# A change to a kernel

A Trainium2 kernel in raw Bass. Each change is traced through the code before it is run; then its result is given, and at the end why.

## The inputs

From the reference program:

~~~python
kernel_name = 'mk_adj_ffn_d1_adj_r2_957d17'
_drawn_inputs = setup_inputs
def setup_inputs(seed: int=0):
    np.random.seed(seed)
    _w = jnp.asarray
    def _rec_inputs():
        import jax
        import jax.numpy as jnp
        _gk = jax.random.key(seed)
        x = -0.0002928 + 1 * jax.random.normal(jax.random.fold_in(_gk, 1), (4096, 256), jnp.float32)
        _a = jax.random.bernoulli(jax.random.fold_in(_gk, 2), 0.000488281, (4096, 4096))
        _a = jnp.logical_or(_a, jnp.swapaxes(_a, -1, -2))
        _a = jnp.logical_or(_a, jnp.eye(4096, dtype=bool))
        _af = _a.astype(jnp.float32)
        _af = _af * jax.random.uniform(jax.random.fold_in(_gk, 3), (4096, 4096), jnp.float32, 0.05, 5.41998)
        adj = _af
        return (x, adj)
    x, adj = _rec_inputs()
    def _L0_gnn_setup():
        import jax, jax.numpy as jnp
        import numpy as np
        N = 4096
        D = 256
        EPS = 1e-12
        key = jax.random.key(seed)
        k1, k2 = jax.random.split(key)
        cur = jax.random.normal(k1, (N, D), dtype=jnp.float32)
        incidence_m = jax.random.normal(k2, (N, N), dtype=jnp.float32)
        return {'cur': cur, 'incidence_m': incidence_m}
    _L0_gnn_all = _L0_gnn_setup()
    _L0_gnn_in = {k: v for k, v in _L0_gnn_all.items() if k in ()}
    del _L0_gnn_all
    def _L0_ffn_setup():
        import jax, jax.numpy as jnp
        import numpy as np
        D_MODEL = 256
        DFF = 1024
        E = 8
        K = 2
        B, N = (2, 1024)
        key = jax.random.key(seed)
        ks = jax.random.split(key, 6)
        x = jax.random.normal(ks[0], (B, N, D_MODEL), dtype=jnp.float32)
        router_w = jax.random.normal(ks[1], (E, D_MODEL), dtype=jnp.float32) * 0.01
        lim1 = float(np.sqrt(6.0 / (D_MODEL + DFF)))
        w1_all = jax.random.uniform(ks[2], (E, DFF, D_MODEL), minval=-lim1, maxval=lim1, dtype=jnp.float32)
        w2_all = jax.random.uniform(ks[3], (E, D_MODEL, DFF), minval=-lim1, maxval=lim1, dtype=jnp.float32)
        b1_all = jax.random.normal(ks[4], (E, DFF), dtype=jnp.float32) * 0.01
        b2_all = jax.random.normal(ks[5], (E, D_MODEL), dtype=jnp.float32) * 0.01
        return {'x': x, 'router_w': router_w, 'w1_all': w1_all, 'b1_all': b1_all, 'w2_all': w2_all, 'b2_all': b2_all}
    _L0_ffn_all = _L0_ffn_setup()
    _L0_ffn_in = {k: v for k, v in _L0_ffn_all.items() if k in ('router_w', 'w1_all', 'b1_all', 'w2_all', 'b2_all')}
    del _L0_ffn_all
    return {'x': x, 'adj': adj, 'L0_ffn_router_w': _L0_ffn_in['router_w'], 'L0_ffn_w1_all': _L0_ffn_in['w1_all'], 'L0_ffn_b1_all': _L0_ffn_in['b1_all'], 'L0_ffn_w2_all': _L0_ffn_in['w2_all'], 'L0_ffn_b2_all': _L0_ffn_in['b2_all']}
def setup_inputs(seed=0):
    import zlib
    import numpy as np
    out = dict(_drawn_inputs(seed))
    spreads = {}
    factors = {'L0_ffn_b1_all': 8.0, 'L0_ffn_b2_all': 8.0}
    for name, (base, spread) in spreads.items():
        noise = np.random.default_rng([zlib.crc32(name.encode()), seed]).standard_normal(out[name].shape)
        drawn = base * np.exp(spread * noise) if base else spread * noise
        out[name] = jnp.asarray(drawn.astype(out[name].dtype))
    for name, factor in factors.items():
        out[name] = (out[name] * factor).astype(out[name].dtype)
    return out
~~~

## The kernel

This version passes the check below. Parts that the changes do not touch are left out, as marked.

~~~python
from contextlib import ExitStack
import concourse.bass as bass
from concourse import mybir
P = 128
F32 = mybir.dt.float32
F16 = mybir.dt.float16
BF16 = mybir.dt.bfloat16
I32 = mybir.dt.int32
ALU = mybir.AluOpType
ACT = mybir.ActivationFunctionType
AX = mybir.AxisListType.X
N, D, DFF, E, K = 4096, 256, 1024, 8, 2
NT = N // P
NPAIR = NT // 2
NQ = NT // 4
UJ = NT // 2
UNIT = UJ * P
DC = D // P
FC = DFF // P
EPS = 1e-5
LNG = 4
LNT = NT // LNG
TT = 256
# ... lines 24 to 36 left out
CUR_UP, ADJ_UP, W_UP, H_UP = 2.0 ** 8, 2.0 ** 4, 2.0 ** 8, 2.0 ** 4
W_LOADED = 2 * 16
CONSTS = 12
SX = 264
def moe_gnn_kernel(nc, x, adj_u, w_all, b1_t, b2_r, rw_t, out):
    with ExitStack() as ctx:
# ... lines 43 to 53 left out
        xall = Wf[:, 0:2 * NT * D].bitcast(F32).rearrange("p (t d) -> p t d", t=NT)
        upper = Wf[:, HE * EW:E * EW]
        adj_sb = upper[:, 0:4 * 2 * UNIT].bitcast(F32).rearrange("p (k n) -> p k n", k=4)
# ... lines 57 to 62 left out
        mu = [parts[2 * b:2 * b + 2] for b in range(4)]
        high = [parts[8 + 2 * b:10 + 2 * b] for b in range(2)]
# ... lines 65 to 67 left out
        R = sb("R", [P, NT * SX + NT * D], F16)
        ch = R[:, 0:NT * SX].rearrange("p (t d) -> p t d", t=NT)
        cl = R[:, NT * SX:].rearrange("p (t d) -> p t d", t=NT)
# ... lines 71 to 82 left out
        assert at <= NT * (SX + D)
# ... lines 84 to 96 left out
        mask_sums = sb("mask_sums", [P, 2, SX])
# ... lines 98 to 105 left out
        stats = sb("stats", [P, NT, 6])
        mv = sb("mv", [P, NT, 2])
        rstd = sb("rstd", [P, NT])
        shift = sb("shift", [P, NT])
        var = sb("var", [P, NT])
        root = sb("root", [P, NT])
        newton = sb("newton", [P, NT])
        cnt = sb("cnt", [P, 2])
# ... lines 114 to 153 left out
        ti = sb("ti", [1, TILES])
        past, pj = (a[0:1, 0:(TILES - EARLY) * E].rearrange("p (t e) -> p t e", e=E) for a in (
            num[:, :, :].rearrange("p u d -> p (u d)"), mask_sums[:, :, :].rearrange("p u d -> p (u d)")))
        te = sb("te", [1, TILES])
        tr = sb("tr", [1, TILES])
        tile_expert = sb("tile_expert", [1, TILES], I32)
        tile_row = sb("tile_row", [1, TILES], I32)
        listed = sb("listed", [P, TILES, SUB, 2], I32)
        mark = sb("mark", [P, HE])
        tok = [sb(f"tok{b}", [P, SUB], I32) for b in range(2)]
        dest = [sb(f"dest{b}", [P, SUB], I32) for b in range(2)]
        gate = [sb(f"gate{b}", [P, SUB]) for b in range(2)]
# ... lines 166 to 171 stand in the diff
        early_xT = PS[:, 7, :].bitcast(F16)
        logits = PS[:, 6, 0:4 * E].rearrange("p (u e) -> p u e", u=4)
        rank = PS[:, 6, 4 * E:8 * E]
        rank_u = rank.rearrange("p (u e) -> p u e", u=4)
        total = PS[:, 6, 8 * E:9 * E]
        h1 = [PS[:, q, :] for q in range(4)]
        yp = [PS[:, 4, :], PS[:, 5, :]]
        last_yp = [PS[:, 4, :], PS[:, 6, :]]
        xT = [PS[:, 6, :].bitcast(F16), PS[:, 7, :].bitcast(F16)]
        adj_in = [sem(f"adj_in{k}") for k in range(4)]
        x_all_in = [sem(f"x_all_in{g}") for g in range(LNG)]
        x_in = sem("x_in")
# ... lines 184 to 195 left out
        stats_ready = sem("stats_ready")
        ln_ready = [sem(f"ln_ready{g}") for g in range(LNG)]
        ch_ready = sem("ch_ready")
        cl_ready = sem("cl_ready")
        high_ready = sem("high_ready")
        positive_ready = sem("positive_ready")
        mask_ready = sem("mask_ready")
        low_ready = sem("low_ready")
        scaled_ready = sem("scaled_ready")
        u_ready = sem("u_ready")
        mask_done = sem("mask_done")
        low_done = sem("low_done")
        acc_done = sem("acc_done")
        cnt_ready = sem("cnt_ready")
        cnt_log_ready = sem("cnt_log_ready")
        cnt_root_ready = sem("cnt_root_ready")
        diag_ready = sem("diag_ready")
        spread_ready = sem("spread_ready")
        scale_row_ready = sem("scale_row_ready")
        hscale_ready = sem("hscale_ready")
        mask_sums_ready = sem("mask_sums_ready")
# ... lines 217 to 219 left out
        x_var_ready = sem("x_var_ready")
        x_log_ready = sem("x_log_ready")
        x_root_ready = sem("x_root_ready")
# ... lines 223 to 249 left out
        def wait(eng, s, value):
            if isinstance(value, int) and value <= 0:
                return
            eng.wait_ge(s, value)
        def waits_apart(eng, *pairs):
            pairs = [(s, v if isinstance(v, int) else eng.to_reg(v)) for s, v in pairs]
            if not all(isinstance(v, int) for _, v in pairs):
# ... lines 257 to 259 left out
        def split_parts(c):
            v, half = c % 2, c // 2 % 2
            if c >= HE * NCH:
                return stage_h[:, v, :], stage_l[:, v, :]
            return tuple(W_mats[:, 2 * (c // NCH) + half, h, v * CH:(v + 1) * CH] for h in range(2))
        def chunks_of(t):
            return [t] if t < 4 else [4, 5] if t == 4 else [t + 1] if t < NT - 1 else []
        block = ctx.enter_context(nc.Block())
        @block.sync
        def _(sp):
            def load_unit(n):
                sp.dma_start(adj_sb[:, n % 4, :], adj_u[n // 4, n % 4]).then_inc(adj_in[n % 4], 16)
            def load_x(p):
                u = 2 * (p % 2)
                sp.dma_start(x1t[:, u:u + 2, :], x[2 * p * P:2 * (p + 1) * P, :].rearrange("(u p) d -> p u d", u=2)
                             ).then_inc(x_in, 16)
            def load_w(c):
                sp.dma_start(stage[:, c % 2, :], w_all[:, c * CH:(c + 1) * CH]).then_inc(wchunk_in[c % 2], 16)
            def store_rows(p):
                u = 2 * (p % 2)
                rows = slice(2 * p * P, 2 * (p + 1) * P)
                sp.wait_ge(rows_low_ready, p + 1)
                sp.dma_start(xn_rows[rows, :].rearrange("(u p) d -> p u d", u=2),
                             xnt_hl[:, :, :]).then_inc(rows_out, 16)
                sp.dma_start(out[rows, :].rearrange("(u p) d -> p u d", u=2),
                             x1t[:, u:u + 2, :]).then_inc(rows_out, 16)
            x_v = x.rearrange("(t p) d -> p t d", p=P)
            for g in range(LNG):
                sp.dma_start(xall[:, g * LNT:(g + 1) * LNT, :],
                             x_v[:, g * LNT:(g + 1) * LNT, :]).then_inc(x_all_in[g], 16)
# ... lines 290 to 292 left out
            sp.dma_start(rw[:, :, :], rw_t).then_inc(small_in, 16)
            sp.dma_start(b1[:, :], b1_t).then_inc(small_in, 16)
            sp.dma_start(b2[:, :, :], b2_r.to_broadcast([P, E, D])).then_inc(small_in, 16)
            load_x(0)
            sp.wait_ge(x_in, 16)
# ... lines 298 to 300 left out
            sp.wait_ge(pads_ready, 3)
            for s in range(SUB):
                rows = slice(N + s * P, N + (s + 1) * P)
                sp.dma_start(out[rows, :], zero).then_inc(pads_out, 16)
                sp.dma_start(xn_rows[rows, :], zero.bitcast(F16)).then_inc(pads_out, 16)
            def store_split(c):
                to = w_split.rearrange("p e (m h n) -> p (e m) h n", m=2, h=2)
                i, v = c // 2 - 2 * HE, c % 2
                for h, part in enumerate((stage_h, stage_l)):
                    sp.dma_start(to[:, i, h, v * CH:(v + 1) * CH], part[:, v, :]).then_inc(wsplit_out[v], 16)
            def load_expert(e):
                for v in range(2):
                    sp.wait_ge(wsplit_out[v], 32 * (NCH // 2) * (e - HE + 1))
                if e >= 4:
                    sp.wait_ge(w_in[e % 2], W_LOADED * (e // 2 + e % 2))
                for half in range(2):
                    part = slice(half * EW // 2, (half + 1) * EW // 2)
                    sp.dma_start(W[:, e, part], w_split[:, e - HE, part]).then_inc(w_in[e % 2], 16)
            def load_list(m, b):
                j = 2 * m + b
                row = sp.value_load(tile_row[0:1, bass.ds(j, 1)], min_val=0, max_val=ROWS - TT)
                wait(sp, listed_in[b], 16 * m)
                sp.dma_start(listed[:, bass.ds(j, 1), :, :].rearrange("p a s w -> p (a s w)"),
                             table[bass.ds(row, TT), :].rearrange("(p s) w -> p (s w)", s=SUB)
                             ).then_inc(listed_in[b], 16)
            for t in range(NT):
                for h in range(2):
                    if t < NT - 2:
                        sp.wait_ge(low_ready, 2 * t + h + 1)
                        load_unit(2 * t + h + 4)
                if t % 2 and t >= 3:
                    p = (t - 3) // 2
                    store_rows(p)
                    if p + 2 < NPAIR:
                        sp.wait_ge(rows_out, 32 * (p + 1))
                        load_x(p + 2)
                for c in chunks_of(t):
                    sp.wait_ge(wlow_ready, c + 1)
                    if c >= HE * NCH:
                        store_split(c)
                    if c + 2 < NT:
                        load_w(c + 2)
                if t == NT - 2:
                    sp.wait_ge(tiles_ready, 2)
                    sp.wait_ge(table_put, 16 * (8 * EQ + 1))
                    for j in range(EARLY):
                        load_list(j // 2, j % 2)
            for b in range(2):
                sp.wait_ge(w_in[b], W_LOADED * (b + 1))
            sp.wait_ge(low_ready, 2 * NT)
# ... lines 351 to 357 stand in the diff
            sp.wait_ge(tiles_ready, 4)
            sp.wait_ge(table_put, 16 * (8 * NQ + 1))
            with sp.Fori(EARLY // 2, LAST) as m:
                load_list(m, 0)
                load_list(m, 1)
            load_list(LAST, 0)
            sp.wait_ge(y_put, 16 * SUB * TILES)
        @block.gpsimd
        def _(pool):
            pool.memset(ident[:, :], 0.0).then_inc(consts, 1)
            pool.memset(tri[:, :], 1.0).then_inc(consts, 1)
            pool.memset(ones[:, :], 1.0).then_inc(consts, 1)
            pool.memset(ch[:, :, D:D + 2], CUR_UP).then_inc(consts, 1)
# ... lines 371 to 373 left out
            pool.affine_select(out=tri[:, :], in_=tri[:, :], compare_op=ALU.is_gt, fill=0.0,
# ... lines 375 to 400 left out
            def gather(m, b):
                j = 2 * m + b
                waits_apart(pool, (tok_ready, j + 1), (xt_ready, j - 1))
                if isinstance(j, int) and j < 2:
                    pool.wait_ge(rows_out, 32 * 2 * EQ)
                    pool.wait_ge(wsplit_out[b], 32 * (E - HE) * NCH // 2)
                if isinstance(j, int) and j == EARLY:
                    pool.wait_ge(rows_out, 32 * NPAIR)
                    pool.wait_ge(pads_out, 16 * 2 * SUB)
                early = isinstance(j, int) and j < EARLY
# ... lines 411 to 414 left out
            def put(m, b):
                j = 2 * m + b
                waits_apart(pool, (y_ready, j + 1))
                for s in range(SUB):
                    if isinstance(m, int) and m == LAST:
# ... lines 420 to 436 left out
            scatter(EQ + 1)
            gather(2, 1)
            put(0, 1)
            step(3)
            with pool.Fori(4, LAST) as m:
                step(m)
            put(LAST - 2, 0)
            gather(LAST, 0)
            put(LAST - 2, 1)
            put(LAST - 1, 0)
            put(LAST - 1, 1)
            put(LAST, 0)
# ... lines 449 to 468 stand in the diff
                act.wait_ge(adj_in[n % 4], 16 * (n // 4 + 1))
                wait(act, acc_done, t - 3)
                act.activation(mu[t % 4][h].bitcast(BF16), adj_sb[:, n % 4, :], ACT.Relu).then_inc(positive_ready, 1)
            def make_mask(t, h):
                act.wait_ge(positive_ready, 2 * t + h + 1)
                act.activation(mu[t % 4][h], mu[t % 4][h].bitcast(BF16), ACT.Sign).then_inc(mask_ready, 1)
            def make_high(t, h):
# ... lines 476 to 502 stand in the diff
                if c < HE * NCH:
                    act.wait_ge(cl_ready, LNG)
                elif c >= HE * NCH + 2:
                    act.wait_ge(wsplit_out[c % 2], 32 * ((c - HE * NCH) // 2))
                act.activation(split_parts(c)[0], stage[:, c % 2, :], ACT.Copy, scale=W_UP).then_inc(whigh_ready, 1)
            def var_root(p):
                act.wait_ge(var_ready, p + 1)
                act.activation(root2[:, :], var2[:, :], ACT.Ln).then_inc(var_log_ready, 1)
                act.wait_ge(var_log_ready, p + 1)
                act.activation(root2[:, :], root2[:, :], ACT.Exp, scale=-0.5).then_inc(var_root_ready, 1)
            def rows_high(p):
                act.wait_ge(xn_ready, p + 1)
                wait(act, rows_out, 32 * p)
                act.activation(xnt_hl[:, :, 0:D], xnt[:, :, :], ACT.Copy, scale=CUR_UP).then_inc(rows_high_ready, 1)
            def copy_turned(p):
                act.wait_ge(turn_ready, p + 1)
                wait(act, logits_ready, p)
                act.activation(xnT[:, :], turned, ACT.Copy).then_inc(xnT_ready, 1)
            def exps(q):
# ... lines 522 to 545 stand in the diff
                    exps((t - 6) // 4)
# ... lines 547 to 552 stand in the diff
                if t + 1 < NT:
                    positive(t + 1, 1)
                if t % 2 and t >= 3:
                    copy_turned((t - 3) // 2)
                scale_mask_sums(t)
                if t + 1 < NT:
                    make_mask(t + 1, 1)
                if t % 2 == 0 and t >= 2:
                    var_root((t - 2) // 2)
                for c in chunks_of(t):
                    weight_high(c)
            def hidden(m, b):
                j = 2 * m + b
                e = act.value_load(tile_expert[0:1, bass.ds(j, 1)], min_val=0, max_val=E - 1)
                for q in range(4):
                    wait(act, h1_ready, 4 * j + q + 1)
                    wait(act, hl_ready, 4 * j + q - 3)
                    for f in range(2 * q, 2 * q + 2):
                        ins = act.activation(h32[:, f * TT:(f + 1) * TT],
                                             h1[q][:, (f % 2) * TT:(f % 2 + 1) * TT], ACT.Relu,
                                             scale=H_UP / (W_UP * CUR_UP), bias=b1[:, bass.ds(e * FC + f, 1)])
                    ins.then_inc(relu_ready, 1)
            def x_parts(m, b):
# ... lines 576 to 578 left out
                act.activation(xs[b], early_xT if isinstance(j, int) and j < EARLY else xT[b],
                               ACT.Copy).then_inc(xs_ready, 1)
            act.wait_ge(small_in, 48)
            act.activation(b1[:, :], b1[:, :], ACT.Copy, scale=H_UP).then_inc(b1_ready, 1)
# ... lines 583 to 609 left out
        def _(dve):
            steps = [0]
            def count_step(ins):
                steps[0] += 1
                ins.then_inc(dve_step, 1)
            def then(ins):
                count_step(ins)
# ... lines 617 to 621 left out
            dve.tensor_scalar(pads[:, :, 0], pads[:, :, 0], TT - 1, N, ALU.bitwise_and,
                              ALU.bitwise_or).then_inc(pads_ready, 1)
            dve.memset(pads[:, :, 1], 0).then_inc(pads_ready, 1)
            for b in range(2):
                count_step(dve.memset(scan[b][:, 0:4], 0.0))
            count_step(dve.memset(until[:, 0:4], float(EARLY)))
            count_step(dve.memset(taken[:, E:E + 1], 0.0))
            then(dve.tensor_copy(count[:, :], base[:, :]))
            def newton_step(y, v, a, y0, scale=1.0):
                then(dve.scalar_tensor_tensor(a, y0, -0.5 * scale, y0, ALU.mult, ALU.mult))
                then(dve.tensor_tensor(a, a, v, ALU.mult))
                return dve.scalar_tensor_tensor(y, a, 1.5, y0, ALU.add, ALU.mult)
            def group_stats(g):
# ... lines 635 to 648 stand in the diff
                                         ALU.mult).then_inc(stats_ready, 1)
            def make_low(t, h):
                n = 2 * t + h
                dve.wait_ge(high_ready, n + 1)
                wait(dve, low_done, t - 1)
                if t < 2:
# ... lines 655 to 676 stand in the diff
                w_high, w_low = split_parts(c)
                dve.scalar_tensor_tensor(w_low, stage[:, c % 2, :], W_UP, w_high, ALU.mult,
                                         ALU.subtract).then_inc(wlow_ready, 1)
            def residual(t):
                b, p = t % 2, t // 2
                dve.wait_ge(acc_done, t + 1)
                dve.wait_ge(mask_sums_ready, t + 1)
                if t == 0:
                    dve.wait_ge(pads_out, 16 * 2 * SUB)
                dve.tensor_tensor(num[:, b, 0:D + 1], acc[b][:, 0:D + 1], mask_sums[:, b, 0:D + 1],
                                  ALU.add).then_inc(num_ready, 1)
                dve.wait_ge(num_ready, t + 1)
                then(dve.reciprocal(rec[:, b:b + 1], num[:, b, D:D + 1]))
                dve.wait_ge(x_in, 16 * (p + 1))
                then(dve.scalar_tensor_tensor(x1t[:, t % 4, :], num[:, b, 0:D], rec[:, b:b + 1],
                                              x1t[:, t % 4, :], ALU.mult, ALU.add))
                count_step(dve.bn_stats(st2[:, b, :], x1t[:, t % 4, :]))
# ... lines 694 to 699 left out
            def norm_rows(p):
# ... lines 701 to 704 left out
                for u in range(2):
                    ins = dve.tensor_scalar(xnt[:, u, :], x1t[:, 2 * (p % 2) + u, :], mv2[:, u, 0:1],
                                            rs2[:, u:u + 1], ALU.subtract, ALU.mult)
                ins.then_inc(xn_ready, 1)
            def rows_low(p):
                dve.wait_ge(rows_high_ready, p + 1)
                dve.scalar_tensor_tensor(xnt_hl[:, :, D:2 * D], xnt[:, :, :], CUR_UP, xnt_hl[:, :, 0:D],
# ... lines 712 to 741 left out
            def list_places(q):
                dve.wait_ge(rank_ready, q + 1)
                then(dve.tensor_tensor(pos[:, :, :], rank_u, count[:, :].unsqueeze(1).to_broadcast([P, 4, E]),
                                       ALU.add))
                then(dve.tensor_tensor(count[:, :], count[:, :], total, ALU.add))
                then(dve.tensor_tensor(place[:, :, :, :], oh[:, :, :, :],
                                       pos[:, :, :].unsqueeze(1).to_broadcast([P, 2, 4, E]), ALU.mult))
                dve.wait_ge(table_put, 128 * q + 16)
                dve.tensor_copy(entry_gate, gates[:, :, :])
                then(dve.tensor_scalar(entry[:, :, :, 0], entry[:, :, :, 0], 4 * P, None, ALU.add))
                with nc.allow_low_precision(reason="row numbers are whole and below 2^24"):
                    dve.tensor_reduce(slots[:, :, :], place[:, :, :, :], AX, ALU.add).then_inc(slots_ready, 1)
# ... lines 754 to 762 stand in the diff
                ins.then_inc(ln_ready[g], 1)
            ends = scan[1][:, 4:4 + E]
            def run_ends():
                a, b = scan
                then(dve.tensor_tensor(b[:, 4:4 + E], a[:, 4:4 + E], a[:, 3:3 + E], ALU.add))
                then(dve.tensor_tensor(a[:, 4:4 + E], b[:, 4:4 + E], b[:, 2:2 + E], ALU.add))
                then(dve.tensor_tensor(b[:, 4:4 + E], a[:, 4:4 + E], a[:, 0:E], ALU.add))
            def find_tiles(tiles, n, past, pj, rows):
                def row_b(a):
                    return a.unsqueeze(1).to_broadcast([1, n, E])
                then(dve.tensor_tensor(past, ti[:, tiles].unsqueeze(2).to_broadcast([1, n, E]),
                                       row_b(ends[0:1, :]), ALU.is_ge))
                then(dve.tensor_tensor(pj, past, row_b(jump[0:1, :]), ALU.mult))
                then(dve.tensor_reduce(te[:, tiles], past, AX, ALU.add))
                then(dve.tensor_reduce(tr[:, tiles], pj, AX, ALU.add))
                dve.tensor_scalar(tile_expert[:, tiles], te[:, tiles], float(E - 1), None, ALU.min
                                  ).then_inc(tiles_ready, 1)
                dve.tensor_tensor(tile_row[:, tiles], rows[:, tiles], tr[:, tiles], ALU.add).then_inc(tiles_ready, 1)
            def early_tiles():
# ... lines 782 to 791 left out
                find_tiles(slice(0, EARLY), EARLY, early_past[:, :, :], early_jump[:, :, :], row0)
                dve.wait_ge(tiles_ready, 2)
                then(dve.tensor_scalar(row0[:, :], ti[:, :], taken[0:1, 0:1], float(TT), ALU.add, ALU.mult))
            def late_tiles():
# ... lines 796 to 802 left out
                find_tiles(slice(EARLY, TILES), TILES - EARLY, past, pj, row0)
# ... lines 804 to 809 left out
            def h_parts(m, b):
                j = 2 * m + b
                wait(dve, yp_ready, j - 1)
                for q in range(4):
                    s = slice(q * 512, (q + 1) * 512)
# ... lines 815 to 818 left out
            def outputs(m, b, banks=None):
# ... lines 820 to 837 left out
                bank = early_yp if isinstance(j, int) and j < EARLY else yp[b]
                dve.scalar_tensor_tensor(y32[b], bank.rearrange("p (s d) -> p s d", s=SUB),
                                         1 / (H_UP * W_UP), b2[:, bass.ds(e, 1), :].to_broadcast([P, SUB, D]),
                                         ALU.mult, ALU.add).then_inc(y_step, 1)
                dve.wait_ge(y_step, 2 * (j + 1))
                for s in range(SUB):
                    ins = dve.tensor_scalar(y_out[b][:, s, :], y32[b][:, s, :], gate[b][:, s:s + 1], None, ALU.mult)
                ins.then_inc(y_ready, 1)
            def step(m, b, more_tokens=True):
                if more_tokens:
                    tokens(m + 1, b)
                h_parts(m, b)
# ... lines 850 to 872 stand in the diff
                    first_choice((t - 6) // 4)
                if t % 4 == 3 and t >= 7:
                    second_choice((t - 7) // 4)
# ... lines 876 to 883 stand in the diff
                    add_mask(t, h)
                for h in range(2):
                    add_high(t, h)
                if t % 2 == 0 and t >= 2:
                    norm_rows((t - 2) // 2)
                if t % 4 == 1 and t >= 5:
                    less_max((t - 5) // 4)
                for c in chunks_of(t):
                    weight_low(c)
                if t == NT - 3:
                    early_tiles()
                if t == NT - 1:
                    tokens(0, 0)
                    tokens(0, 1)
            residual(NT - 1)
# ... lines 899 to 926 left out
                step(m, 1)
            step(LAST - 1, 0)
            step(LAST - 1, 1, more_tokens=False)
            step(LAST, 0, more_tokens=False)
            outputs(LAST, 0, banks=last_yp)
        @block.tensor
        def _(pe):
            warm_in = ch[:, 0:2, 0:D]
            def warm(count):
                for _ in range(count):
                    pe.matmul(turned, ident16[:, :], warm_in, start=True, stop=True)
            pe.wait_ge(consts, CONSTS)
# ... lines 939 to 953 stand in the diff
                wait(pe, high_ready, 2 * t + h + 1)
                if h == 0:
                    wait(pe, num_ready, t - 1)
                for jj in range(UJ):
                    jt = h * UJ + jj
                    pe.matmul(o, high[r % 2][h][:, jj * P:(jj + 1) * P], ch[:, jt, 0:D + 1],
                              start=(jt == 0), stop=False)
            def low_pass(q, r, h):
                t, o = 4 * q + r, acc[r % 2][:, 0:D + 1]
                wait(pe, low_ready, 2 * t + h + 1)
                for jj in range(UJ):
                    ins = pe.matmul(o, low[r % 2][h][:, jj * P:(jj + 1) * P], ch[:, h * UJ + jj, 0:D + 1],
                                    start=False, stop=False)
                if h == 1:
                    ins.then_inc(low_done, 1)
# ... lines 969 to 984 stand in the diff
                wait(pe, xnT_ready, pair)
                for u in range(2):
                    for c in range(DC):
                        s = slice(c * P, (c + 1) * P)
                        ins = pe.transpose(turned[:, u * D + c * P:u * D + (c + 1) * P], xnt[:, u, s],
                                           ident[:, :])
                ins.then_inc(turn_ready, 1)
            def router(pair, at, quad):
                wait(pe, xnT_ready, pair + 1)
                if at == 0:
                    wait(pe, z_ready, quad)
                if isinstance(pair, int) and pair == 0:
                    pe.wait_ge(small_in, 48)
                for u in range(2):
                    for c in range(DC):
                        ins = pe.matmul(logits[:, 2 * at + u, :], xnT[:, u * D + c * P:u * D + (c + 1) * P],
                                        rw[:, c, :], start=(c == 0), stop=(c == DC - 1))
                ins.then_inc(logits_ready, 1)
            def ranks(quad):
                wait(pe, sel_ready, quad + 1)
                sel_f = sel[:, :, :].rearrange("p u e -> p (u e)")
                pe.matmul(rank, tri[:, :], sel_f, start=True, stop=False)
                for d in range(1, 4):
                    pe.matmul(rank[:, d * E:4 * E], ones[:, :], sel_f[:, 0:(4 - d) * E], start=False, stop=(d == 3))
                for u in range(4):
                    ins = pe.matmul(total, ones[:, :], sel[:, u, :], start=(u == 0), stop=(u == 3))
                ins.then_inc(rank_ready, 1)
            def period(q, r):
                first = isinstance(q, int) and q == 0
                if first and r == 0:
                    for h in range(2):
                        pe.wait_ge(ch_ready, 2 * h + 2)
# ... lines 1017 to 1030 stand in the diff
                if r == 3:
                    turn(2 * q)
                high_pass(q, r, 0)
                spread_scales(q, r)
                high_pass(q, r, 1)
                if r == 1 and not first:
                    router(2 * q - 1, 1, q - 1)
                if r == 3:
                    router(2 * q, 0, q)
                low_pass(q, r, 0)
                low_pass(q, r, 1)
            def body(q):
                for r in range(4):
# ... lines 1044 to 1051 left out
            def hidden(m, b, between=None):
# ... lines 1053 to 1057 left out
                for q in range(4):
                    if isinstance(j, int) and j == 0:
                        pe.wait_ge(*((num_ready, NT - 1 + q) if q < 2 else (mask_sums_ready, NT - 3 + q)))
# ... lines 1061 to 1063 left out
                    for f in range(2 * q, 2 * q + 2):
                        o = h1[q][:, (f % 2) * TT:(f % 2 + 1) * TT]
                        for c in range(DC):
# ... lines 1067 to 1071 left out
                            ins = pe.matmul(o, w1l, x_high, start=False, stop=(c == DC - 1))
                    ins.then_inc(h1_ready, 1)
            def x_turn(m, b):
                j = 2 * m + b
                wait(pe, xg_in[b], 16 * SUB * (m + 1))
                early = isinstance(j, int) and j < EARLY
                bank = early_xT if early else xT[b]
                wait(pe, xs_ready, j if early else j - 1)
                for h in range(2):
                    for s in range(SUB):
                        for c in range(DC):
                            at = h * DC * TT + c * TT + s * P
                            ins = pe.transpose(bank[:, at:at + P],
                                               xg[b][:, s, h * D + c * P:h * D + (c + 1) * P], ident16[:, :])
                ins.then_inc(xt_ready, 1)
            def second(m, b, banks=None):
                j = 2 * m + b
                e = pe.value_load(tile_expert[0:1, bass.ds(j, 1)], min_val=0, max_val=E - 1)
                early = isinstance(j, int) and j < EARLY
                bank = early_yp if early else yp[b]
                wait(pe, y_ready, j if early else j - 1)
                for s in range(SUB):
                    for f in range(FC):
                        if s == 0 and f % 2 == 0:
                            wait(pe, hl_ready, 4 * j + f // 2 + 1)
                        fs = slice(f * TT + s * P, f * TT + (s + 1) * P)
# ... lines 1098 to 1101 left out
                        ins = pe.matmul(o, hh[b][:, fs], w2l, start=False, stop=(f == FC - 1))
                    if banks or s == SUB - 1:
                        ins.then_inc(yp_ready, 1)
            def step(m, b, more=True):
# ... lines 1106 to 1108 left out
                if not (isinstance(m, int) and 2 * m + b == 0):
# ... lines 1110 to 1132 left out
def kernel(x, adj, L0_ffn_router_w, L0_ffn_w1_all, L0_ffn_b1_all, L0_ffn_w2_all, L0_ffn_b2_all):
# ... lines 1134 to 1138 left out
    adj_u = c(a(adj).reshape(NPAIR, 2, P, 2, UJ, P).transpose(0, 1, 3, 5, 4, 2)).reshape(NPAIR, 4, P, UNIT)
# ... lines 1140 to 1156 left out
~~~

## The check

Each version is built for the chip and then run in the instruction-level simulator with its race detector on. The run must end, and the outputs must be finite and agree with the reference within bounds. A version can fail by a data race, a semaphore race, a deadlock, NaN or inf, wrong values, a read of memory that it has not written, or a refusal by the build. The simulator fills memory that was never written with NaN and refuses most reads of bytes that still belong to an earlier tile.

## Change 1, to the kernel above

~~~diff
--- before.py
+++ after.py
@@ -166,6 +166,7 @@
         PS = ctx.enter_context(nc.psum_tensor("PS", [P, 8, 512], F32))
         acc = [PS[:, u, :] for u in range(2)]
         macc = [PS[:, 2 + u, :] for u in range(2)]
+        macc0 = PS[:, 7, :]
         turned = PS[:, 4, :]
         spread = PS[:, 5, 0:P]
         early_yp = PS[:, 5, :]
@@ -351,7 +352,7 @@
             load_expert(HE)
             load_expert(HE + 1)
             sp.wait_ge(acc_done, NT)
-            sp.wait_ge(u_ready, 2 * NT)
+            sp.wait_ge(u_ready, 2 * (NT - 1))
             for e in range(HE + 2, E):
                 load_expert(e)
             store_rows(NPAIR - 1)
@@ -449,20 +450,21 @@
         @block.scalar
         def _(act):
             def norm(g):
-                act.wait_ge(stats_ready, g // 2 + 1)
                 for t in range(g * LNT, (g + 1) * LNT):
                     ins = act.activation(xall[:, t, :], xall[:, t, :], ACT.Identity, bias=shift[:, t:t + 1],
                                          scale=rstd[:, t:t + 1])
                 ins.then_inc(ln_ready[g], 1)
             def cur_high(g):
-                act.wait_ge(ln_ready[g], 1)
-                sl = slice(g * LNT, (g + 1) * LNT)
-                act.activation(ch[:, sl, 0:D], xall[:, sl, :], ACT.Copy).then_inc(ch_ready, 1)
-            def x_root(half):
-                tiles = slice(2 * half * LNT, 2 * (half + 1) * LNT)
-                act.wait_ge(x_var_ready, half + 1)
+                act.wait_ge(stats_ready, g + 1)
+                for t in range(g * LNT, (g + 1) * LNT):
+                    ins = act.activation(ch[:, t, 0:D], xall[:, t, :], ACT.Identity, bias=shift[:, t:t + 1],
+                                         scale=rstd[:, t:t + 1])
+                ins.then_inc(ch_ready, 1)
+            def x_root(g):
+                tiles = slice(g * LNT, (g + 1) * LNT)
+                act.wait_ge(x_var_ready, g + 1)
                 act.activation(root[:, tiles], var[:, tiles], ACT.Ln).then_inc(x_log_ready, 1)
-                act.wait_ge(x_log_ready, half + 1)
+                act.wait_ge(x_log_ready, g + 1)
                 act.activation(root[:, tiles], root[:, tiles], ACT.Exp, scale=-0.5).then_inc(x_root_ready, 1)
             def positive(t, h):
                 n = 2 * t + h
@@ -476,27 +478,32 @@
                 n = 2 * t + h
                 act.wait_ge(adj_in[n % 4], 16 * (n // 4 + 1))
                 wait(act, low_done, t - 1)
-                wait(act, u_ready, 2 * (t - 1))
+                if t == 2:
+                    act.wait_ge(acc_done, 1)
+                wait(act, u_ready, 2 * (t - 2))
                 act.activation(high[t % 2][h], adj_sb[:, n % 4, :], ACT.Copy, scale=ADJ_UP).then_inc(high_ready, 1)
             def count_root(t):
                 b = slice(t % 2, t % 2 + 1)
-                act.wait_ge(cnt_ready, t + 1)
+                n = t + 1 if t > 1 else 2 - t
+                act.wait_ge(cnt_ready, n)
                 act.activation(cnt_root[:, b], cnt[:, b], ACT.Ln, scale=1 / (CUR_UP * ADJ_UP ** 2)
                                ).then_inc(cnt_log_ready, 1)
-                act.wait_ge(cnt_log_ready, t + 1)
+                act.wait_ge(cnt_log_ready, n)
                 act.activation(cnt_root[:, b], cnt_root[:, b], ACT.Exp, scale=-0.5).then_inc(cnt_root_ready, 1)
-                act.wait_ge(cnt_root_ready, t + 1)
-                wait(act, spread_ready, t)
+            def make_diag(t):
+                b = slice(t % 2, t % 2 + 1)
+                act.wait_ge(cnt_root_ready, t + 1 if t > 1 else 1)
+                wait(act, spread_ready, t - 1)
                 act.activation(diag[:, :], ident16[:, :], ACT.Identity, scale=cnt_root[:, b]).then_inc(diag_ready, 1)
             def copy_spread(t):
-                act.wait_ge(spread_ready, t + 1)
-                wait(act, scaled_ready, 2 * t)
+                act.wait_ge(spread_ready, t)
+                wait(act, scaled_ready, 2 * (t - 1))
                 act.activation(scale_row[:, :], spread, ACT.Copy).then_inc(scale_row_ready, 1)
             def scale_mask_sums(t):
                 b = t % 2
-                act.wait_ge(hscale_ready, t + 1)
+                act.wait_ge(hscale_ready, max(t + 1, 2))
                 wait(act, num_ready, t - 1)
-                act.activation(mask_sums[:, b, 0:D + 1], macc[b][:, 0:D + 1], ACT.Identity,
+                act.activation(mask_sums[:, b, 0:D + 1], (macc[b] if t else macc0)[:, 0:D + 1], ACT.Identity,
                                scale=hscale[:, b:b + 1]).then_inc(mask_sums_ready, 1)
             def weight_high(c):
                 act.wait_ge(wchunk_in[c % 2], 16 * (c // 2 + 1))
@@ -522,24 +529,35 @@
                 act.wait_ge(z_ready, q + 1)
                 act.activation(ez[:, :, :], z[:, :, :], ACT.Exp).then_inc(exp_ready, 1)
             act.preload_act_table_set("natural_log_exp_and_others")
-            positive(0, 0)
-            make_mask(0, 0)
+            x_root(0)
+            cur_high(0)
             make_high(0, 0)
-            x_root(0)
-            norm(0)
-            cur_high(0)
+            x_root(1)
             cur_high(1)
-            positive(0, 1)
-            make_mask(0, 1)
+            x_root(2)
             make_high(0, 1)
-            x_root(1)
+            cur_high(2)
+            x_root(3)
+            cur_high(3)
+            make_high(1, 0)
+            make_high(1, 1)
             norm(2)
-            cur_high(2)
-            cur_high(3)
-            for t in range(NT):
-                if t > 0:
-                    make_high(t, 0)
-                    make_high(t, 1)
+            count_root(1)
+            make_diag(1)
+            norm(3)
+            positive(2, 0)
+            copy_spread(1)
+            make_mask(2, 0)
+            positive(2, 1)
+            make_mask(2, 1)
+            count_root(0)
+            scale_mask_sums(0)
+            scale_mask_sums(1)
+            weight_high(0)
+            weight_high(1)
+            for t in range(2, NT):
+                make_high(t, 0)
+                make_high(t, 1)
                 if t % 2 and t >= 3:
                     rows_high((t - 3) // 2)
                 if t % 4 == 2 and t >= 6:
@@ -547,6 +565,7 @@
                 if t + 1 < NT:
                     positive(t + 1, 0)
                 count_root(t)
+                make_diag(t)
                 if t + 1 < NT:
                     make_mask(t + 1, 0)
                 copy_spread(t)
@@ -635,14 +654,14 @@
                 dve.wait_ge(x_all_in[g], 16)
                 for t in range(g * LNT, (g + 1) * LNT):
                     count_step(dve.bn_stats(stats[:, t, :], xall[:, t, :]))
-            def group_scales(half):
-                tiles = slice(2 * half * LNT, 2 * (half + 1) * LNT)
+            def group_scales(g):
+                tiles = slice(g * LNT, (g + 1) * LNT)
                 after()
                 for t in range(tiles.start, tiles.stop):
                     count_step(dve.bn_aggr(mv[:, t, :], stats[:, t, :]))
                 after()
                 dve.tensor_scalar(var[:, tiles], mv[:, tiles, 1], EPS, None, ALU.add).then_inc(x_var_ready, 1)
-                dve.wait_ge(x_root_ready, half + 1)
+                dve.wait_ge(x_root_ready, g + 1)
                 then(newton_step(rstd[:, tiles], var[:, tiles], newton[:, tiles], root[:, tiles]))
                 then(dve.tensor_scalar(rstd[:, tiles], rstd[:, tiles], CUR_UP, None, ALU.mult))
                 dve.scalar_tensor_tensor(shift[:, tiles], mv[:, tiles, 0], -1.0, rstd[:, tiles], ALU.mult,
@@ -655,22 +674,26 @@
                     dve.wait_ge(table_put, 16)
                 dve.scalar_tensor_tensor(low[t % 2][h], adj_sb[:, n % 4, :], ADJ_UP, high[t % 2][h], ALU.mult,
                                          ALU.subtract).then_inc(low_ready, 1)
+            def make_mask(t, h):
+                n = 2 * t + h
+                dve.wait_ge(adj_in[n % 4], 16)
+                dve.tensor_scalar(mu[t][h], adj_sb[:, n % 4, :], 0.0, None, ALU.is_gt).then_inc(mask_ready, 1)
             def counts(t):
                 b = t % 2
-                dve.wait_ge(mask_done, t + 1)
-                dve.tensor_scalar(cnt[:, b:b + 1], macc[b][:, D:D + 1], CUR_UP, None, ALU.max).then_inc(cnt_ready, 1)
+                dve.wait_ge(mask_done, t + 1 if t > 1 else 2 - t)
+                dve.tensor_scalar(cnt[:, b:b + 1], (macc[b] if t else macc0)[:, D:D + 1], CUR_UP, None, ALU.max).then_inc(cnt_ready, 1)
             def head_scale(t):
                 b = slice(t % 2, t % 2 + 1)
-                dve.wait_ge(cnt_root_ready, t + 1)
+                dve.wait_ge(cnt_root_ready, t + 1 if t > 1 else 2 - t)
                 newton_step(hscale[:, b], cnt[:, b], cnt_newton[:, b], cnt_root[:, b],
                             1 / (CUR_UP * ADJ_UP ** 2)).then_inc(hscale_ready, 1)
             def add_mask(t, h):
                 m = mu[t % 4][h].rearrange("p (j i) -> p j i", j=UJ)
-                dve.wait_ge(scale_row_ready, t + 1)
+                dve.wait_ge(scale_row_ready, t)
                 dve.tensor_tensor(m, m, scale_row[:, :].unsqueeze(1).to_broadcast([P, UJ, P]), ALU.mult
                                   ).then_inc(scaled_ready, 1)
             def add_high(t, h):
-                dve.wait_ge(scaled_ready, 2 * t + h + 1)
+                dve.wait_ge(scaled_ready, 2 * (t - 1) + h + 1)
                 dve.tensor_tensor(mu[t % 4][h], mu[t % 4][h], high[t % 2][h], ALU.add).then_inc(u_ready, 1)
             def weight_low(c):
                 dve.wait_ge(whigh_ready, c + 1)
@@ -754,9 +777,11 @@
             def cur_low(g):
                 sl = slice(g * LNT, (g + 1) * LNT)
                 dve.wait_ge(ch_ready, g + 1)
+                dve.wait_ge(ln_ready[g], 1)
                 dve.tensor_tensor(cl[:, sl, :], xall[:, sl, :], ch[:, sl, 0:D], ALU.subtract).then_inc(cl_ready, 1)
             def norm(g):
-                dve.wait_ge(stats_ready, g // 2 + 1)
+                dve.wait_ge(stats_ready, g + 1)
+                dve.wait_ge(ch_ready, g + 1)
                 for t in range(g * LNT, (g + 1) * LNT):
                     ins = dve.tensor_scalar(xall[:, t, :], xall[:, t, :], rstd[:, t:t + 1], shift[:, t:t + 1],
                                             ALU.mult, ALU.add)
@@ -850,23 +875,42 @@
                 if not (isinstance(m, int) and 2 * m + b == 0):
                     outputs(*((m - 1, 1) if b == 0 else (m, 0)))
             group_stats(0)
+            group_scales(0)
             group_stats(1)
-            group_scales(0)
-            norm(1)
+            group_scales(1)
+            make_mask(0, 0)
             make_low(0, 0)
             group_stats(2)
+            group_scales(2)
             group_stats(3)
-            group_scales(1)
-            norm(3)
+            group_scales(3)
+            make_mask(0, 1)
             make_low(0, 1)
-            for g in range(LNG):
-                cur_low(g)
-            for t in range(NT):
-                if t > 0:
-                    make_low(t, 0)
+            make_mask(1, 0)
+            make_low(1, 0)
+            make_mask(1, 1)
+            make_low(1, 1)
+            norm(0)
+            cur_low(0)
+            counts(1)
+            norm(1)
+            cur_low(1)
+            head_scale(1)
+            cur_low(2)
+            cur_low(3)
+            for h in range(2):
+                add_mask(1, h)
+            for h in range(2):
+                add_high(1, h)
+            counts(0)
+            head_scale(0)
+            residual(0)
+            weight_low(0)
+            weight_low(1)
+            for t in range(2, NT):
+                make_low(t, 0)
                 counts(t)
-                if t > 0:
-                    make_low(t, 1)
+                make_low(t, 1)
                 if t % 2 and t >= 3:
                     rows_low((t - 3) // 2)
                 if t % 4 == 2 and t >= 6:
@@ -876,8 +920,7 @@
                 if t % 4 == 0 and t >= 8:
                     list_places((t - 8) // 4)
                 head_scale(t)
-                if t > 0:
-                    residual(t - 1)
+                residual(t - 1)
                 if t % 2 == 0 and t >= 2:
                     variances((t - 2) // 2)
                 for h in range(2):
@@ -939,15 +982,16 @@
             pe.wait_ge(ch_ready, 1)
             warm(12)
             def mask_pass(q, r, h):
-                t, o = 4 * q + r, macc[r % 2][:, 0:D + 1]
+                first = isinstance(q, int) and q == 0 and r == 0
+                t, o = 4 * q + r, (macc0 if first else macc[r % 2])[:, 0:D + 1]
                 wait(pe, mask_ready, 2 * t + h + 1)
                 if h == 0:
-                    wait(pe, mask_sums_ready, t - 1)
+                    wait(pe, mask_sums_ready, t - 1 if not (isinstance(t, int) and t == 2) else 0)
                 for jj in range(UJ):
                     jt = h * UJ + jj
                     ins = pe.matmul(o, mu[r][h][:, jj * P:(jj + 1) * P], ch[:, jt, 0:D + 1],
-                                    start=(jt == 0), stop=(jt == NT - 1))
-                if h == 1:
+                                    start=(jt == 0), stop=(jt == NT - 1 and not first))
+                if h == 1 and not first:
                     ins.then_inc(mask_done, 1)
             def high_pass(q, r, h):
                 t, o = 4 * q + r, acc[r % 2][:, 0:D + 1]
@@ -969,16 +1013,26 @@
             def u_pass(q, r):
                 t, o = 4 * q + r, acc[r % 2][:, 0:D]
                 for h in range(2):
-                    wait(pe, u_ready, 2 * t + h + 1)
+                    wait(pe, u_ready, 2 * (t - 1) + h + 1)
                     for jj in range(UJ):
                         jt = h * UJ + jj
                         ins = pe.matmul(o, mu[r][h][:, jj * P:(jj + 1) * P], cl[:, jt, :],
                                         start=False, stop=(jt == NT - 1))
                 ins.then_inc(acc_done, 1)
+            def cur_low_passes():
+                for jt in range(NT):
+                    if jt % LNT == 0:
+                        pe.wait_ge(cl_ready, jt // LNT + 1)
+                    h, jj = divmod(jt, UJ)
+                    s = slice(jj * P, (jj + 1) * P)
+                    a = pe.matmul(acc[0][:, 0:D], high[0][h][:, s], cl[:, jt, :], start=False, stop=(jt == NT - 1))
+                    m = pe.matmul(macc0[:, 0:D], mu[0][h][:, s], cl[:, jt, :], start=False, stop=(jt == NT - 1))
+                a.then_inc(acc_done, 1)
+                m.then_inc(mask_done, 1)
             def spread_scales(q, r):
                 t = 4 * q + r
-                wait(pe, diag_ready, t + 1)
-                wait(pe, scale_row_ready, t)
+                wait(pe, diag_ready, t)
+                wait(pe, scale_row_ready, t - 1)
                 pe.matmul(spread, ones[:, :], diag[:, :], start=True, stop=True).then_inc(spread_ready, 1)
             def turn(pair):
                 wait(pe, xn_ready, pair + 1)
@@ -1017,14 +1071,21 @@
                         mask_pass(0, 0, h)
                         high_pass(0, 0, h)
                         low_pass(0, 0, h)
-                    spread_scales(0, 0)
+                    return
+                if first and r == 1:
+                    for h in range(2):
+                        mask_pass(0, 1, h)
+                    for h in range(2):
+                        high_pass(0, 1, h)
+                    for h in range(2):
+                        low_pass(0, 1, h)
+                    spread_scales(0, 1)
+                    cur_low_passes()
                     return
                 mask_pass(q, r, 0)
                 mask_pass(q, r, 1)
                 if r == 0 and not (isinstance(q, int) and q < 2):
                     ranks(q - 2)
-                if first and r == 1:
-                    pe.wait_ge(cl_ready, LNG)
                 u_pass(*((q - 1, 3) if r == 0 else (q, r - 1)))
                 if r == 1 and not first:
                     turn(2 * q - 1)
~~~

### Trace

1. The hunks, in order.
- PS views: adds `macc0 = PS[:, 7, :]`, the bank of `early_xT` and `xT[1]`.
- sync: the `u_ready` wait becomes `2 * (NT - 1)` = 62.
- scalar, first: `norm` loses its wait. `cur_high` normalises raw `xall` into `ch`. `x_root` goes per group.
- scalar, second: `make_high`, `count_root`, `make_diag`, `copy_spread` and `scale_mask_sums` are renumbered, and tile 0 reads `macc0`.
- scalar, third and fourth: a new prologue; the loop starts at t = 2; `make_diag(t)` is added.
- vector, first: `group_scales` per group.
- vector, second: a new vector `make_mask` increments `mask_ready`; `counts`, `head_scale`, `add_mask` and `add_high` are renumbered.
- vector, third: `cur_low` waits on `ln_ready[g]`; `norm` waits on `stats_ready` and `ch_ready`.
- vector, fourth and fifth: a new prologue; the loop starts at t = 2.
- tensor: tile 0 goes to `macc0`; new `cur_low_passes`; spread and u counts move by one tile; `period(0, 1)` is special.

2. Does normalisation stay ordered? Vector `group_scales(0)` raises `x_var_ready` to 1, scalar `x_root(0)` answers with `x_root_ready` 1, and `stats_ready` becomes 1. `cur_high(0)` waits for `stats_ready` 1. Groups 1, 2 and 3 meet `x_root(1)`, `x_root(2)`, `x_root(3)` at 2, 3, 4. Vector `norm(g)` overwrites `xall` only after `dve.wait_ge(ch_ready, g + 1)`. Scalar `norm(2)` and `norm(3)` follow `cur_high(2)` and `cur_high(3)` on the scalar queue, which the Trainium skill calls strict FIFO, and those waited for `stats_ready` 3 and 4. `cur_low` waits for both `ch_ready` and `ln_ready[g]`. The dataflow closes.

3. Is the vector `make_mask` legal, and is its adjacency unit safe from reload? `tensor_scalar(mu[t][h], adj_sb[:, n % 4, :], 0.0, None, ALU.is_gt)` reads fp32 and writes fp16 in SBUF. It runs for n = 0 to 3, each after `adj_in[n]` >= 16. SP reloads slot 0 after `low_ready` 1, raised by `make_low(0, 0)`, which follows `make_mask(0, 0)` on the in-order vector queue. This gives `mask_ready` 4.

4. Tensor engine, tile 0. `mask_pass(0,0,h)` waits `mask_ready` 1 and 2 and writes bank 7; the high and low passes write bank 0. In `period(0,1)`, `mask_pass` waits 3 and 4 and raises `mask_done` to 1, which `counts(1)` takes as `2 - t` = 1. `spread_scales(0,1)` waits `diag_ready` 1. `cur_low_passes` waits `cl_ready` 1 to 4 at jt = 0, 8, 16, 24, adds into banks 0 and 7 without `start`, then raises `acc_done` to 1 and `mask_done` to 2. `counts(0)` waits 2. The two open groups are in different banks, so neither's first-matmul clear touches the other.

5. Could `positive(4, h)` overwrite `mu[0]` under the last `m` matmul, since `acc_done` 1 belongs to the matmul before it? The scalar queue has passed `count_root(0)`, which waits `cnt_ready` 2, raised by `counts(0)` after `mask_done` 2. This closes on `wait_ge(mask_done, ...)`.

6. Renumbered scale chain. `count_root(1)` waits `cnt_ready` 1, `make_diag(1)` waits `cnt_root_ready` 1, `copy_spread(1)` waits `spread_ready` 1, and `add_mask(1)` waits `scale_row_ready` 1. Then `add_high(1)` waits `scaled_ready` 1 and 2 and raises `u_ready` to 2, which `u_pass(0,1)` asks for at `2 * (1 - 1) + h + 1`. At t = 31 the final `u_ready` is 62, agreeing with SP's 62. `scale_mask_sums(0)` waits `hscale_ready` 2, met by `head_scale(1)` and `head_scale(0)`.

7. The block that was removed also carried increments. Gone from the scalar stream are `positive(0, 0)`, `positive(0, 1)` and, since the loop starts at 2, the `positive(1, 0)` and `positive(1, 1)` that iteration 0 issued. Each ended in `.then_inc(positive_ready, 1)`, four increments in all. The vector `make_mask` that replaces them increments `mask_ready`, not `positive_ready`. Who still waits on `positive_ready`?

8. The scalar `make_mask` lies between two scalar hunks and is unchanged: `act.wait_ge(positive_ready, 2 * t + h + 1)`. In the new prologue the scalar queue runs `positive(2, 0)`, whose increment takes `positive_ready` from 0 to 1. Then it runs `copy_spread(1)`, and then `make_mask(2, 0)`, which waits for 2 * 2 + 0 + 1 = 5. In the earlier version four prior calls plus this one made 5; now the value is 1.

9. Can anything else supply the missing four? The printed increments of `positive_ready` are all in `positive`, which runs only on scalar. The next call, `positive(2, 1)`, stands after the blocked wait on the same queue. The earlier numbering matched `positive` one for one, so an unseen extra increment would have been wrong there; the omitted lines give no sign of one.

10. Does the machine reach the wait, or does something stop it earlier? `positive(2, 0)` needs `adj_in[0]` 32; SP loads unit 4 after `low_ready` 1, and its `acc_done` value is -1, which `wait` skips. `copy_spread(1)` needs `spread_ready` 1: tensor needs `low_ready` 4 and `diag_ready` 1, both produced before this point. Vector reaches `counts(1)` and `head_scale(1)` as in step 6. The scalar queue therefore arrives at `make_mask(2, 0)` and stays.

11. What follows: `count_root(0)` never runs, so vector stops in `head_scale(0)` at `cnt_root_ready` 2. Tensor stops in `mask_pass(0, 2, 0)` at `mask_ready` 5, because only 4 exist. SP, after loading units 4 and 5, stops at `wlow_ready` 1.

12. Remaining place: `mask_ready` now has two incrementing engines. Scalar's first increment would follow `copy_spread(1)`, which follows tensor's wait for `mask_ready` 4, so the vector increments are ordered ahead of it. Bank 7 is read by `counts(0)` and `scale_mask_sums(0)` long before `early_xT`. Neither yields an earlier fault.

13. Weighing: the buffer ordering, bank use and other counters line up. The one mismatch is the untouched `positive_ready` threshold: 5 wanted, 1 reachable, on every schedule. The forecast is a hang at scalar `make_mask(2, 0)`.

Verdict before the run: it deadlocks (chance of passing: 3 in 100).

### Result

The version deadlocked.

~~~text
DeadlockException: Deadlock detected!
simulate(): machine quiescent with 50 timeline(s) still parked — deadlock:
  core 0 I-1139: parked on SemWait { wait: SyncWait { sync_type: semaphore, id: 134, ant_name: Some("positive_ready"), wait_mode: sem_ge_imm, wait_value: Some(5), wait_reg: None }, receive_overhead_ns: 8 }
  core 0 I-3283: parked on SemWait { wait: SyncWait { sync_type: semaphore, id: 144, ant_name: Some("cnt_root_ready"), wait_mode: sem_ge_imm, wait_value: Some(2), wait_reg: None }, receive_overhead_ns: 7 }
[cut]
~~~

## Trying a fix

Steps 7 and 8 found it: I-1139, parked on positive_ready at 5, is scalar make_mask(2, 0), while positive(2, 0) has raised only 1. I-3283, at cnt_root_ready 2, is head_scale(0) from step 11. The wait must count from tile 2: 2 * (t - 2) + h + 1.

~~~diff
--- before.py
+++ after.py
@@ -473,5 +473,5 @@
                 act.activation(mu[t % 4][h].bitcast(BF16), adj_sb[:, n % 4, :], ACT.Relu).then_inc(positive_ready, 1)
             def make_mask(t, h):
-                act.wait_ge(positive_ready, 2 * t + h + 1)
+                act.wait_ge(positive_ready, 2 * (t - 2) + h + 1)
                 act.activation(mu[t % 4][h], mu[t % 4][h].bitcast(BF16), ACT.Sign).then_inc(mask_ready, 1)
             def make_high(t, h):
~~~

The scalar calls of positive and make_mask both start at tile 2, so the waits become 1, 2, 3 and so on, each met by the matching positive call. The count for mask_ready continues at 5, and count_root(0) then frees head_scale(0). The printed counters for tiles 2 and later agree when recounted. What remains is a left-out wait that still uses an old number, or a fault after the prologue that the hang hid; a pass is the likelier outcome. Chance of passing: 84 in 100.

The patched version passed the check.

The pass confirms that the old count in scalar `make_mask` was the fault, and that no second fault in the simulator lay behind the hang; the patched version was not run on a chip. The patch cures it: each wait again asks for its own `positive` increment and adds no further order. It gives up nothing of the change, and the printed code shows no other place to mend.

## Why change 1 failed

A threshold must cover the increment it waits for, and must not exceed the increments that can arrive while the wait holds. The code gives this rule. Before the change, two scalar `positive` calls for every tile from 0 kept count and threshold in step. A chip would hang too; the Trainium skill's page "Debugging Trainium Hangs" lists an unsatisfiable semaphore wait as a cause.

The trace in hindsight. Steps 7 and 8 decided it, and they hold. Step 11's vector stop is confirmed as well; its tensor and SP stops are not in the printed part of the message. Step 9 leaned on lines left out for any other increment of `positive_ready`; the parked wait settles that none raised it to the threshold. The points closed in steps 2 to 6 and 12 (normalisation order, the bank 7 accumulator, the renumbered scale chain) are settled for the simulator by the patched version, which differs only in the one threshold.

To carry over. When a change removes calls or moves them to another engine, as here for the first tiles of a pipeline, recount every semaphore those calls incremented. Include the waits in helper functions that the diff leaves untouched, and compare each threshold with the increments that can still arrive while the wait holds.
